# A change to a kernel

A Trainium2 kernel in raw Bass. Each change is traced through the code before it is run; then its result is given, and at the end why.

## The inputs

From the reference program:

~~~python
kernel_name = 'mk_adaln_d1_jaxref_r8_272dc4'
~~~

The reference program's inputs, by name, type and shape:

~~~text
L0_attn_x: float32 [8, 256, 256]
L0_attn_rms1_w: float32 [256]
L0_attn_rms2_w: float32 [256]
L0_attn_Wq: float32 [256, 1536]
L0_attn_Wk: float32 [256, 1536]
L0_attn_Wv: float32 [256, 3072]
L0_attn_Wa: float32 [256, 32]
L0_attn_Wb: float32 [256, 32]
L0_attn_Wg: float32 [256, 3072]
L0_attn_dt_bias: float32 [32]
L0_attn_A_log: float32 [32]
L0_attn_conv_q_w: float32 [1536, 4]
L0_attn_conv_k_w: float32 [1536, 4]
L0_attn_conv_v_w: float32 [3072, 4]
L0_attn_gnorm_w: float32 [96]
L0_attn_Wo: float32 [3072, 256]
L0_attn_W1: float32 [256, 704]
L0_attn_W3: float32 [256, 704]
L0_attn_W2: float32 [704, 256]
L0_ffn_gate_w: float32 [256, 8]
L0_ffn_w1: float32 [8, 256, 128]
L0_ffn_b1: float32 [8, 128]
L0_ffn_w2: float32 [8, 128, 256]
L0_ffn_b2: float32 [8, 256]
L0_ffn_shared_w1: float32 [256, 256]
L0_ffn_shared_b1: float32 [256]
L0_ffn_shared_w2: float32 [256, 256]
L0_ffn_shared_b2: float32 [256]
L0_c: float32 [8, 256]
L0_wmod: float32 [256, 1536]
~~~

## The kernel

This version passes the check below. Parts that the changes do not touch are left out, as marked.

~~~python
from contextlib import ExitStack
import concourse.bass as bass
from concourse import mybir
F32 = mybir.dt.float32
BF16 = mybir.dt.bfloat16
U32 = mybir.dt.uint32
ALU = mybir.AluOpType
ACT = mybir.ActivationFunctionType
AX_X = mybir.AxisListType.X
B, T, D = 8, 256, 256
H, DK, DV = 32, 48, 96
TAPS = 4
INTER = 704
E, HID = 8, 128
SH = 2 * HID
P = 128
KT = D // P
CH = T // P
QH = 4
NQ = H // QH
# ... lines 21 to 23 left out
STEPS = NQ * B
U = CH * QH
LEVELS = 7
REFINE = 2
NB = 3
TILES = B * T // P
GT = 4
GROUPS = TILES // GT
GTOK = GT * P
MT = (INTER + P - 1) // P
RMS_EPS = 1e-5
L2_EPS = 1e-6
ATANH = [1.0 / (2 * k + 1) for k in range(9)]
C_ID, C_MASK, C_HEAD, C_IOTA = 0, P, P * (1 + LEVELS), P * (1 + LEVELS) + 2
C_COLS = C_IOTA + E
def wait(eng, sem, value):
    if not (isinstance(value, int) and value <= 0):
        eng.wait_ge(sem, value)
def wait_apart(eng, sem, value, passed):
    if isinstance(value, int):
        wait(eng, sem, value)
    else:
        eng.wait_ge(sem, value)
        eng.sem_inc(passed, 1)
def groups(eng, turn):
    turn(0)
    with eng.Fori(1, GROUPS) as g:
        turn(g)
class Chain:
    def __init__(self, eng, sem, turn=0, per=0):
        self.eng, self.sem, self.base, self.per, self.n = eng, sem, turn * per, per, 0
    def link(self, ins):
        self.n += 1
        ins.then_inc(self.sem, 1)
        self.eng.wait_ge(self.sem, self.base + self.n)
    def add(self, ins):
        self.n += 1
        ins.then_inc(self.sem, 1)
    def sync(self):
        self.eng.wait_ge(self.sem, self.base + self.n)
    def sync_apart(self, passed):
        wait_apart(self.eng, self.sem, self.base + self.n, passed)
    def close(self):
        assert self.n == self.per, (self.n, self.per)
def bc(ap, axis, n):
    v = ap.unsqueeze(axis)
    shape = list(v.shape)
    shape[axis] = n
    return v.broadcast_to(shape)
def prepare(nc, A, mem, scr):
    with ExitStack() as ctx:
        sb = lambda name, shape, dt=F32: ctx.enter_context(nc.sbuf_tensor("p1_" + name, shape, dt))
        sem = lambda name: ctx.enter_context(nc.semaphore("p1_" + name))
        ps = ctx.enter_context(nc.psum_tensor("p1_ps", [P, 8, 512], F32))
        x1 = sb("x1", [P, TILES, D])
        modb = sb("modb", [P, B, 2 * D])
# ... lines 80 to 82 left out
        mod = sb("mod", [B, 6 * D])
# ... lines 84 to 89 left out
        st = sb("st", [P, GT, 6])
        mv = sb("mv", [P, GT, 2])
        var = sb("var", [P, GT])
        rstd = sb("rstd", [P, GT])
        ss = sb("ss", [P, GT])
        ms = sb("ms", [P, GT])
        rr = sb("rr", [P, GT])
        nh = sb("nh", [P, GT])
        sq = sb("sq", [P, GT, D])
        hn = sb("hn", [P, GT, D])
        tmp = {n: sb("t_" + n, [P, GTOK]) for n in ("z", "u", "m", "zz", "z2", "p", "q", "a", "b", "bc", "zero", "zb")}
        ld, ldx, mod_st, modb_ld, scr_st = (sem(n) for n in ("ld", "ldx", "mod_st", "modb_ld", "scr_st"))
        c_silu, mod_ps, mod_ok = (sem(n) for n in ("c_silu", "mod_ps", "mod_ok"))
        dve, half_ok = (sem(n) for n in ("dve", "half_ok"))
        var_ok, rstd_ok, h0_ok, ss_ok, ms_ok, rr_ok, hn_ok, tr_ps, ht_ok = (
            sem(n) for n in ("var_ok", "rstd_ok", "h0_ok", "ss_ok", "ms_ok", "rr_ok", "hn_ok", "tr_ps", "ht_ok"))
        z_ps, absz_ok, u_ok, sp_ok, a_ok, eb_ok, beta_ok, bt_ps, bcum_ok = (
            sem(n) for n in ("z_ps", "absz_ok", "u_ok", "sp_ok", "a_ok", "eb_ok", "beta_ok", "bt_ps", "bcum_ok"))
        acts, done, late, passed, passed_pool = (sem(n) for n in ("acts", "done", "late", "passed", "passed_pool"))
# ... lines 109 to 139 left out
        def _(pe):
# ... lines 141 to 147 left out
            def turn(g):
                pe.wait_ge(hn_ok, (g + 1) * GT)
                wait(pe, ht_ok, g * KT)
                for k in range(KT):
                    for j in range(GT):
                        last = pe.transpose(ps[:, 3 + k, j * P:(j + 1) * P], hn[:, j, k * P:(k + 1) * P],
                                            mem["const"][:, C_ID:C_ID + P])
                    last.then_inc(tr_ps, 1)
# ... lines 156 to 170 left out
        def _(pool):
            pool.memset(nh[:], -0.5).then_inc(half_ok, 1)
            pool.wait_ge(half_ok, 1)
            def turn(g):
                wait_apart(pool, var_ok, g + 1, passed_pool)
                pool.tensor_tensor(rstd[:], var[:], nh[:], ALU.pow).then_inc(rstd_ok, 1)
                wait_apart(pool, ms_ok, g + 1, passed_pool)
                pool.tensor_tensor(rr[:], ms[:], nh[:], ALU.pow).then_inc(rr_ok, 1)
            groups(pool, turn)
        @block.scalar
        def _(act):
            act.wait_ge(ld, 16 * NLD)
            act.activation(cs[:], ct[:], ACT.Silu).then_inc(c_silu, 1)
            def turn(g):
                act.wait_ge(h0_ok, (g + 1) * 2)
                for j in range(GT):
                    act.activation(sq[:, j, :], mem["acc"][:, g * GT + j, :], ACT.Square,
                                   accum_out=ss[:, j:j + 1]).then_inc(ss_ok, 1)
                for k in range(KT):
                    act.wait_ge(tr_ps, g * KT + k + 1)
                    act.activation(mem["hT"][:, k, bass.ts(g, GTOK)], ps[:, 3 + k, :], ACT.Copy,
                                   scale=w1c[:, k:k + 1]).then_inc(ht_ok, 1)
# ... lines 193 to 201 left out
        def _(v):
# ... lines 203 to 222 left out
            def turn(g):
                c = Chain(v, done, g, 3 * GT + 2)
                acc = mem["acc"]
                for j in range(GT):
                    c.add(v.bn_stats(st[:, j, :], x1[:, g * GT + j, :]))
                c.sync_apart(passed)
                for j in range(GT):
                    c.add(v.bn_aggr(mv[:, j, :], st[:, j, :]))
                c.sync()
                v.tensor_scalar(var[:], mv[:, :, 1], RMS_EPS, None, ALU.add).then_inc(var_ok, 1)
                v.wait_ge(rstd_ok, g + 1)
                for j in range(GT):
                    c.add(v.tensor_scalar(acc[:, g * GT + j, :], x1[:, g * GT + j, :], mv[:, j, 0:1], rstd[:, j:j + 1],
                                          ALU.subtract, ALU.mult))
                c.sync()
                for half, op in ((1, ALU.mult), (0, ALU.add)):
                    for b2 in range(2):
                        v2 = acc[:, bass.ds(g * GT + 2 * b2, 2), :]
                        ins = v.tensor_tensor(v2, v2, bc(modb[:, g * 2 + b2, half * D:(half + 1) * D], 1, 2), op)
                        if half:
                            c.add(ins)
                        else:
                            ins.then_inc(h0_ok, 1)
                    c.sync()
                v.wait_ge(ss_ok, (g + 1) * GT)
                v.tensor_scalar(ms[:], ss[:], 1.0 / D, RMS_EPS, ALU.mult, ALU.add).then_inc(ms_ok, 1)
                v.wait_ge(rr_ok, g + 1)
                wait(v, tr_ps, g * KT)
                for j in range(GT):
                    v.tensor_scalar(hn[:, j, :], acc[:, g * GT + j, :], rr[:, j:j + 1], None, ALU.mult).then_inc(hn_ok, 1)
                c.close()
# ... lines 254 to 277 left out
                v.tensor_tensor_scan(t["bc"][:, n * P:(n + 1) * P], t["a"][:, n * P:(n + 1) * P],
                                     t["zero"][:, n * P:(n + 1) * P], 1.0, ALU.mult, ALU.add).then_inc(bcum_ok, 1)
            v.wait_ge(bt_ps, 1)
            for j in range(GT):
                out = mem["beta"][:].rearrange("p (q g a) (c h) -> p a c g q h", q=NQ, g=GROUPS, c=CH)[:, j // 2, j % 2]
                src = ps[:, 2, j * P:(j + 1) * P].rearrange("p (g q h) -> p g q h", g=GROUPS, q=NQ)
                c.add(v.tensor_copy(out, src))
            c.sync()
def delta_rule(nc, A, mem, scr):
    with ExitStack() as ctx:
        sb = lambda name, shape, dt=F32: ctx.enter_context(nc.sbuf_tensor("dr_" + name, shape, dt))
        sem = lambda name: ctx.enter_context(nc.semaphore("dr_" + name))
        ps = ctx.enter_context(nc.psum_tensor("dr_ps", [P, 8, 512], F32))
# ... lines 291 to 331 left out
        half = sb("half", [P, U])
# ... lines 333 to 341 left out
        ident = const[:, C_ID:C_ID + P]
        NT = 2 * PAIRS + VT
        block = ctx.enter_context(nc.Block())
        def steps(eng, turn):
# ... lines 346 to 348 left out
            full = STEPS - 3
# ... lines 350 to 385 left out
        def _(sp):
# ... lines 387 to 407 left out
            def batch(q, b):
# ... lines 409 to 419 left out
                for side in range(2):
                    src = scr["b"][b, bass.ds(q * QH, QH), :].rearrange("(a s) t -> s a t", s=2)[side]
# ... lines 422 to 601 left out
        def _(v):
            on = {n: nothing for n in PIECES}
            def merge1(st, l, g):
# ... lines 605 to 609 left out
                v.tensor_tensor((tn if l == 0 else w16)[:, us, :], ps[:, (X0, X1)[g], :].rearrange("p (u n) -> p u n", u=QH),
                                bc(mask[:, l, :], 1, QH), ALU.mult).then_inc(s["mask_ok"], 1)
            def taps(st, n, part):
# ... lines 613 to 615 left out
                for x, t in (order[3 * part:3 * part + 3]):
# ... lines 617 to 621 left out
                    v.scalar_tensor_tensor(y[:, slot, x:T], ps[:, (A0, A1)[n % 2], off:off + T - x],
                                           cw[:, t, TAPS - 1 - x:TAPS - x], y[:, slot, x:T],
                                           ALU.mult, ALU.add).then_inc(s["tap"], 1)
            def decays(st, c):
                it, m = st
                v.wait_ge(s["a_ld"], (it + 1) * 16)
                for h in range(QH):
                    u = c * QH + h
                    v.tensor_tensor_scan(dec[:, u, :], abc[:, m, h, c * P:(c + 1) * P], ident, 0.0,
                                         ALU.mult, ALU.add).then_inc(s["dec_ok"], 1)
            def gains(st):
# ... lines 633 to 638 left out
                v.tensor_scalar(e2[:, m].rearrange("p (c h) -> p c h", c=CH), n4[:, :, 1, :], L2_EPS, DK * RMS_EPS,
                                ALU.add, ALU.mult).then_inc(s["rk"], 1)
# ... lines 641 to 643 left out
                v.tensor_tensor(gam[:, m], rkk[:], mem["beta"][:, it, :], ALU.mult).then_inc(s["gam_ok"], 1)
            def keys(st):
# ... lines 646 to 648 left out
                v.tensor_tensor(cj[:], gam[:, m, 0:QH], dec[:, 0:QH, P - 1], ALU.mult).then_inc(s["cj_ok"], 1)
                v.wait_ge(s["cj_ok"], it + 1)
                v.wait_ge(s["kt_ps"], it + 1)
                v.tensor_tensor(kg[:, m], ps[:, A1, 0:QH * 64].rearrange("p (h d) -> p h d", h=QH),
                                bc(cj[:], 2, 64), ALU.mult).then_inc(s["kg_ok"], 1)
            def decayed(st, c, side):
# ... lines 655 to 657 left out
                for a in range(PAIRS):
                    u = c * QH + 2 * a + side
                    ins = v.scalar_tensor_tensor(
                        am[:, m, u], ps[:, (A0, A1)[side], a * 2 * P:(a + 1) * 2 * P].rearrange("p (n t) -> p n t", n=2),
                        gam[:, m, u:u + 1], bc(dec[:, u, :], 1, 2), ALU.mult, ALU.mult)
                ins.then_inc(s["am_ok"], 1)
            def values(st, c):
# ... lines 665 to 667 left out
                v.tensor_tensor(rhs[:, m, c].rearrange("p (h d) -> p h d", h=QH),
                                ps[:, CX, 0:QV].rearrange("p (h d) -> p h d", h=QH),
                                bc(nrm[:, m, c * QH:(c + 1) * QH], 2, DV), ALU.mult).then_inc(s["r_ok"], 1)
            def residual(st, c, r):
                it, m = st
                v.wait_ge(s["res_ps"], (it * 2 + c) * REFINE + r + 1)
                v.tensor_tensor(r16[:], rhs[:, m, c], ps[:, CX, 0:QV], ALU.subtract).then_inc(s["rs_ok"], 1)
# ... lines 675 to 682 left out
            def ks(st):
                it, m = st
                v.wait_ge(s["ks_ps"], it + 1)
                v.tensor_tensor(rhs[:, m, 1], rhs[:, m, 1], ps[:, CX, 0:QV], ALU.subtract).then_inc(s["r1_ok"], 1)
            def mean(st, c):
# ... lines 688 to 692 left out
                v.scalar_tensor_tensor(vo[:], mso[:], 1.0 / DV, e2[:, m, c * QH:(c + 1) * QH], ALU.mult,
                                       ALU.add).then_inc(s["vo_ok"], 1)
            def gated(st, c):
                it, m = st
                v.wait_ge(s["fo_ok"], it * CH + c + 1)
                for h in range(QH):
                    hs = slice(h * DV, (h + 1) * DV)
                    v.scalar_tensor_tensor(og[:, c, hs], ps[:, CO, hs], fo[:, h:h + 1], gs[:, m, c, hs], ALU.mult,
                                           ALU.mult).then_inc(s["og_ok"], 1)
            def acc(st, c):
                it, m = st
                v.wait_ge(s["wo_ps"], it * CH + c + 1)
                at = mem["acc"][:, (it % B) * CH + c, :]
                v.tensor_tensor(at, at, ps[:, CO, 0:D], ALU.add).then_inc(s["acc_ok"], 1)
            on.update(merge1=merge1, taps=taps, decays=decays, gains=gains, keys=keys, decayed=decayed, values=values,
                      residual=residual, state_out=state, ks=ks, mean=mean, gated=gated, acc=acc)
            v.memset(wqk[:], 0.0).then_inc(s["set_ok"], 1)
            v.memset(cw[:], 0.0).then_inc(s["set_ok"], 1)
            v.memset(S[:], 0.0).then_inc(s["set_ok"], 1)
            v.memset(mso[:], 0.0).then_inc(s["acc_ok"], 1)
            v.wait_ge(s["set_ok"], 6)
            run(v, on)
        @block.scalar
        def _(act):
            on = {n: nothing for n in PIECES}
            def merge2(st, l, g):
                it, m = st
                us = slice(QH * g, QH * g + QH)
                if 0 < l < LEVELS - 1:
                    act.wait_ge(s["p2"], (it * (LEVELS - 2) + l - 1) * 2 + g + 1)
                    act.copy(tn[:, us, :], ps[:, (X2, X1)[g], :].rearrange("p (u n) -> p u n", u=QH)).then_inc(s["tn_ok"], 1)
                act.wait_ge(s["p3"], (it * LEVELS + l) * 2 + g + 1)
                dst = tf[:, m, us, :] if l == LEVELS - 1 else tt[:, us, :]
                act.copy(dst, ps[:, (X0, X2)[g], :].rearrange("p (u n) -> p u n", u=QH)).then_inc(s["tt_ok"], 1)
            def qk_(st, n):
                it, m = st
                act.wait_ge(s["qk_ps"], it * 2 + n + 1)
                wait(act, s["v_ok"], it * VT)
# ... lines 731 to 733 left out
            def qk_silu(st, n):
                it, m = st
                wait(act, s["kk_ps"], it * CH)
                wait(act, s["kqb_ok"], it * PAIRS)
# ... lines 738 to 742 left out
                wait(act, s["n_ps"], it)
# ... lines 744 to 752 left out
            def v_silu(st, n):
                it, m = st
                wait(act, s["vt_ps"], it * CH)
# ... lines 756 to 759 left out
            def gate(st, c):
                it, m = st
                act.wait_ge(s["g_ps"], it * CH + c + 1)
                wait(act, s["og_ok"], (it - NB + 1) * CH * QH)
# ... lines 764 to 769 left out
            def round_(st, c):
                it, m = st
                act.wait_ge(s["r_ok"], it * CH + 1)
                act.copy(rhs16[:, m, 0, :], rhs[:, m, 0, :]).then_inc(s["r16_ok"], 1)
            def copy_w(it, c, n):
                k = (it * 2 + c) * (REFINE + 1) + n + 1
                act.copy(w[:, c, :], ps[:, CW, 0:QV]).then_inc(s["w_ok"], 1)
# ... lines 777 to 784 left out
            def squares(st, c):
                it, m = st
                act.wait_ge(s["o_ps"], it * CH + c + 1)
                act.activation(sqo[:], ps[:, CO, 0:QV], ACT.Square).then_inc(s["sqo_ok"], 1)
            def ks(st):
                it, m = st
                act.wait_ge(s["r1_ok"], it + 1)
                act.copy(rhs16[:, m, 1, :], rhs[:, m, 1, :]).then_inc(s["r1h_ok"], 1)
# ... lines 793 to 798 left out
            on.update(merge2=merge2, qk=qk_, qk_silu=qk_silu, v=v_, v_silu=v_silu, gate=gate, negate=negate, round=round_,
                      w0=w0, delta=delta, state_out=lambda st: squares(st, 0), out=squares, ks=ks, oT=turn_out)
# ... lines 801 to 803 left out
        def _(pool):
            on = {n: nothing for n in PIECES}
            def squares(st, n):
                it, m = st
                wait_apart(pool, s["n_ps"], it, s["passed_pool"])
                wait_apart(pool, s["qk_ok"], it * 2 * PAIRS + n * PAIRS + 1, s["passed_pool"])
                pool.tensor_tensor(sq[:, 1 - n, 0, :].rearrange("p (c t) -> p c t", c=CH), qk[:, 0, :, 1 - n, :],
                                   qk[:, 0, :, 1 - n, :], ALU.mult).then_inc(s["sq_ok"], 1)
            def gains(st):
                it, m = st
                wait_apart(pool, s["nk"], it + 1, s["passed_pool"])
                pool.tensor_tensor(nrm[:, m], kk[:], half[:], ALU.pow).then_inc(s["nrm_ok"], 1)
                wait_apart(pool, s["qk_ok"], (it + 1) * 2 * PAIRS, s["passed_pool"])
                wait_apart(pool, s["b_ld"], (it + 1) * 32, s["passed_pool"])
                for a in range(PAIRS):
                    pool.tensor_tensor(kqb[:, m, a], qk[:, a, 1], bc(bcb[:, m, a, :], 1, 2), ALU.mult).then_inc(s["kqb_ok"], 1)
            def select(st, c):
                it, m = st
                us = slice(c * QH, (c + 1) * QH)
                wait_apart(pool, s["b16_c"], it * CH + c + 1, s["passed_pool"])
                pool.affine_select(b16[:, m, us, :], b16[:, m, us, :], [[0, QH], [-1, P]], ALU.not_equal, 1.0, base=0,
                                   channel_multiplier=1).then_inc(s["b16_ok"], 1)
                pool.affine_select(am[:, m, us, 0, :], am[:, m, us, 0, :], [[0, QH], [-1, P]], ALU.not_equal, 1.0, base=0,
                                   channel_multiplier=1).then_inc(s["ia_ok"], 1)
            def scale(st, c):
                it, m = st
                wait_apart(pool, s["vo_ok"], it * CH + c + 1, s["passed_pool"])
                pool.tensor_tensor(fo[:], vo[:], nhalf[:], ALU.pow).then_inc(s["fo_ok"], 1)
            on.update(qk_silu=squares, gains=gains, negate=select, mean=scale)
            pool.memset(half[:], 0.5).then_inc(s["set_ok"], 1)
            pool.memset(nhalf[:], -0.5).then_inc(s["set_ok"], 1)
            pool.memset(vo[:], 1.0).then_inc(s["set_ok"], 1)
            pool.wait_ge(s["set_ok"], 6)
            run(pool, on)
def experts(nc, A, mem, scr):
    with ExitStack() as ctx:
        sb = lambda name, shape, dt=F32: ctx.enter_context(nc.sbuf_tensor("ex_" + name, shape, dt))
        sem = lambda name: ctx.enter_context(nc.semaphore("ex_" + name))
        ps = ctx.enter_context(nc.psum_tensor("ex_ps", [P, 8, 512], F32))
        W1 = sb("W1", [P, KT, INTER])
        W3 = sb("W3", [P, KT, INTER])
        W2 = sb("W2", [P, MT, D])
        w2c = sb("w2c", [P, KT])
        gate_w = sb("gate_w", [P, KT, E])
        ew1 = sb("ew1", [P, KT, E, HID])
        eb1 = sb("eb1", [P, E])
        ew2 = sb("ew2", [P, E, D])
        b2 = sb("b2", [E + 1, D])
# ... lines 852 to 866 stand in the diff
        top = sb("top", [P, GT, E])
        idx = sb("idx", [P, GT, E], U32)
        idf = sb("idf", [P, GT, 2])
        dl = sb("dl", [P, GT])
        ed = sb("ed", [P, GT])
        pr = sb("pr", [P, GT, 2])
        g2 = sb("g2", [P, GT, E])
        gates = sb("gates", [P, GT, 16])
        gT9 = sb("gT9", [E + 1, GTOK])
# ... lines 876 to 1087 stand in the diff
                v.tensor_tensor(dl[:], top[:, :, 1], top[:, :, 0], ALU.subtract).then_inc(s["dl_ok"], 1)
                for j in range(GT):
                    c.add(v.max_index(idx[:, j, :], top[:, j, :], lg[:, j, :]))
                c.sync()
                c.link(v.tensor_copy(idf[:], idx[:, :, 0:2]))
                v.wait_ge(s["ed_ok"], g + 1)
                c.link(v.tensor_scalar(dl[:], ed[:], 1.0, None, ALU.add))
                c.link(v.reciprocal(pr[:, :, 0], dl[:]))
                c.link(v.tensor_tensor(pr[:, :, 1], pr[:, :, 0], ed[:], ALU.mult))
                for j in range(GT):
                    for n, dst in ((0, gates[:, j, 0:E]), (1, g2[:, j, :])):
                        c.add(v.tensor_scalar(dst, const[:, C_IOTA:C_IOTA + E], idf[:, j, n:n + 1], pr[:, j, n:n + 1],
                                              ALU.is_equal, ALU.mult))
                c.sync()
                v.tensor_tensor(gates[:, :, 0:E], gates[:, :, 0:E], g2[:], ALU.add).then_inc(s["gates_ok"], 1)
                v.wait_ge(s["y0_ps"], g + 1)
                wait(v, s["out_st"], g * 16)
                v.tensor_copy(yo[:].rearrange("p (n j) d -> p n (j d)", n=2), ps[:, 6:8, :]).then_inc(s["y0_ok"], 1)
                v.wait_ge(s["y0_ok"], g + 1)
                for e in range(E):
                    v.wait_ge(s["e_ps"], g * E + e + 1)
                    if e:
                        v.wait_ge(s["e_ok"], (g * E + e) * GT)
                    for j in range(GT):
                        v.scalar_tensor_tensor(yo[:, j, :], ps[:, 2 * (e % 2) + j // 2, (j % 2) * D:(j % 2 + 1) * D],
                                               gates[:, j, e:e + 1], yo[:, j, :], ALU.mult, ALU.add).then_inc(s["e_ok"], 1)
# ... lines 1114 to 1125 stand in the diff
        mem = {
            "const": sb("const", [P, C_COLS]),
            "id16": sb("id16", [P, P], BF16),
            "mask": sb("mask", [P, LEVELS, P], BF16),
            "acc": sb("acc", [P, TILES, D]),
            "hT": sb("hT", [P, KT, B * T]),
            "beta": sb("beta", [P, STEPS, U]),
        }
        scr = {
            "mod": nc.dram_tensor("scr_mod", (B, 6 * D), F32, kind="Internal").ap(),
            "a": nc.dram_tensor("scr_a", (B, H, T), F32, kind="Internal").ap(),
            "b": nc.dram_tensor("scr_b", (B, H, P), F32, kind="Internal").ap(),
        }
        prepare(nc, A, mem, scr)
        delta_rule(nc, A, mem, scr)
        experts(nc, A, mem, scr)
def constants():
    import numpy as np
    c = np.zeros((P, C_COLS), np.float32)
    i = np.arange(P)
    c[:, C_ID:C_ID + P] = np.eye(P)
    for l in range(LEVELS):
        size = 1 << l
        same = i[:, None] // (2 * size) == i[None, :] // (2 * size)
        other = i[:, None] // size != i[None, :] // size
        c[:, C_MASK + l * P:C_MASK + (l + 1) * P] = (same & other) | (i[:, None] == i[None, :])
    c[0:64, C_HEAD] = 1.0
    c[64:128, C_HEAD + 1] = 1.0
    c[:, C_IOTA:C_IOTA + E] = np.arange(E)
    return c
_ATTN = ["x", "rms1_w", "rms2_w", "Wq", "Wk", "Wv", "Wa", "Wb", "Wg", "dt_bias", "A_log", "conv_q_w", "conv_k_w",
         "conv_v_w", "gnorm_w", "Wo", "W1", "W3", "W2"]
_FFN = ["gate_w", "w1", "b1", "w2", "b2", "shared_w1", "shared_b1", "shared_w2", "shared_b2"]
def kernel(**inputs):
# ... lines 1160 to 1164 left out
    host = {n: np.asarray(inputs[full]) for n, full in named.items()}
    host["c"] = host["c"].T.reshape(KT, P, B).transpose(1, 0, 2)
    host["b1"] = host["b1"].T
    for n in ("rms1_w", "rms2_w", "shared_b1"):
# ... lines 1169 to 1172 left out
    A = {n: nc.dram_tensor("in_" + n, a.shape, mybir.dt.from_np(a.dtype), kind="ExternalInput").ap()
         for n, a in host.items()}
    A["out"] = nc.dram_tensor("out", (B, T, D), F32, kind="ExternalOutput").ap()
    adaln_block(nc, A)
    r = run_bass_kernel_spmd(nc, [{"in_" + n: a for n, a in host.items()}], core_ids=[0])
    return r.results[0]["out"]
~~~

## The check

Each version is built for the chip and then run in the instruction-level simulator with its race detector on. The run must end, and the outputs must be finite and agree with the reference within bounds. A version can fail by a data race, a semaphore race, a deadlock, NaN or inf, wrong values, a read of memory that it has not written, or a refusal by the build. The simulator fills memory that was never written with NaN and refuses most reads of bytes that still belong to an earlier tile.

## Change 1, to the kernel above

~~~diff
--- before.py
+++ after.py
@@ -852,15 +852,17 @@
         sw1 = sb("sw1", [P, KT, SH])
         sb1 = sb("sb1", [P, SH // P])
         sw2 = sb("sw2", [P, SH // P, D])
-        modb = sb("modb", [P, 2, 4, D])
-        xg = sb("xg", [P, GT, D])
+        modb = sb("modb", [P, 2, 2, 4, D])
+        xg = sb("xg", [P, 2, GT, D])
         x2 = sb("x2", [P, GT, D])
-        hn = sb("hn", [P, GT, D])
+        hn1 = sb("hn1", [P, GT, D])
+        hn2 = sb("hn2", [P, GT, D])
         sq = sb("sq", [P, GT, D])
         ss, ms, rr, nh, var, rstd = (sb(n, [P, GT]) for n in ("ss", "ms", "rr", "nh", "var", "rstd"))
         st = sb("st", [P, GT, 6])
         mv = sb("mv", [P, GT, 2])
         fT = sb("fT", [P, KT, GTOK])
+        xT = sb("xT", [P, KT, GTOK])
         s1 = sb("s1", [P, 2, GTOK])
         gT = sb("gT", [P, MT, GTOK])
         lg = sb("lg", [P, GT, E])
@@ -876,212 +878,284 @@
         shT = sb("shT", [P, SH // P, GTOK])
         he = sb("he", [P, 2, GTOK])
         yo = sb("yo", [P, GT, D])
-        names = """ld x_ld mod_ld out_st set_ok ss_ok ms_ok rr_ok hn_ok tr_ps fT_ok h1_ps s1_ok gT_ok o2_ps x2_ok
-            var_ok rstd_ok lg_ps dl_ok ed_ok gates_ok gt_ps gt9_ok sh_ps shT_ok he_ps he_ok y0_ps y0_ok e_ps e_ok out_ok
-            chain passed passed_pool passed_sp""".split()
+        names = """f_ld w2_ld m_ld x_ld mod_ld out_st set_ok ss_ok ms_ok rr_ok hn1_ok t1_ps fT_ok h1_ps s1_ok gT_ok o2_ps x2_ok
+            var_ok rstd_ok hn2_ok t2_ps xT_ok lg_ps dl_ok ed_ok gates_ok gt_ps gt9_ok sh_ps shT_ok he_ps he_ok y0_ps y0_ok
+            e_ps e_ok out_ok chain passed passed_pool""".split()
         s = {n: sem(n) for n in names}
         const = mem["const"]
         ident = const[:, C_ID:C_ID + P]
         acc = mem["acc"]
         SLOTS = SH // P
-        LDS = 15
         block = ctx.enter_context(nc.Block())
         @block.sync
         def _(sp):
             k_of = lambda ap: ap.rearrange("(k p) n -> p k n", k=KT)
             full = (INTER // P) * P
-            loads = [(W1[:], k_of(A["W1"])), (W3[:], k_of(A["W3"])),
-                     (W2[:, 0:MT - 1, :], A["W2"][0:full, :].rearrange("(t p) n -> p t n", p=P)),
-                     (W2[0:INTER - full, MT - 1, :], A["W2"][full:INTER, :]),
-                     (w2c[:], A["rms2_w"]),
-                     (gate_w[:], k_of(A["gate_w"]))]
+            x_v = A["x"].rearrange("b (c p) d -> p (b c) d", p=P)
+            o_v = A["out"].rearrange("b (c p) d -> p (b c) d", p=P)
+            def tokens(g):
+                sp.dma_start(modb[:, g % 2], scr["mod"][2 * g:2 * g + 2, 2 * D:6 * D].rearrange("b (n d) -> b n d", n=4)
+                             .partition_broadcast(P)).then_inc(s["mod_ld"], 16)
+                sp.dma_start(xg[:, g % 2], x_v[:, g * GT:(g + 1) * GT, :]).then_inc(s["x_ld"], 16)
+            for dst, src in ((w2c[:], A["rms2_w"]), (W1[:], k_of(A["W1"])), (W3[:], k_of(A["W3"]))):
+                sp.dma_start(dst, src).then_inc(s["f_ld"], 16)
+            for dst, src in ((W2[:, 0:MT - 1, :], A["W2"][0:full, :].rearrange("(t p) n -> p t n", p=P)),
+                             (W2[0:INTER - full, MT - 1, :], A["W2"][full:INTER, :])):
+                sp.dma_start(dst, src).then_inc(s["w2_ld"], 16)
+            tokens(0)
+            loads = [(gate_w[:], k_of(A["gate_w"])), (sw1[:], k_of(A["shared_w1"])), (sb1[:], A["shared_b1"])]
             for k in range(KT):
                 loads.append((ew1[:, k], A["w1"][:, k * P:(k + 1) * P, :].rearrange("e p h -> p e h")))
-            loads += [(eb1[:], A["b1"]), (ew2[:], A["w2"].rearrange("e h d -> h e d")),
+            loads += [(eb1[:], A["b1"]), (sw2[:], A["shared_w2"].rearrange("(t p) d -> p t d", p=P)),
                       (b2[0:E, :], A["b2"]), (b2[E:E + 1, :], A["shared_b2"].rearrange("(a d) -> a d", a=1)),
-                      (sw1[:], k_of(A["shared_w1"])), (sb1[:], A["shared_b1"]),
-                      (sw2[:], A["shared_w2"].rearrange("(t p) d -> p t d", p=P))]
-            assert len(loads) == LDS
+                      (ew2[:], A["w2"].rearrange("e h d -> h e d"))]
+            assert len(loads) == 10
             for dst, src in loads:
-                sp.dma_start(dst, src).then_inc(s["ld"], 16)
-            x_v = A["x"].rearrange("b (c p) d -> p (b c) d", p=P)
-            o_v = A["out"].rearrange("b (c p) d -> p (b c) d", p=P)
-            def turn(g):
-                wait_apart(sp, s["out_ok"], g, s["passed_sp"])
-                sp.dma_start(modb[:], scr["mod"][bass.ds(g * 2, 2), 2 * D:6 * D].rearrange("b (n d) -> b n d", n=4)
-                             .partition_broadcast(P)).then_inc(s["mod_ld"], 16)
-                sp.dma_start(xg[:], x_v[:, bass.ts(g, GT), :]).then_inc(s["x_ld"], 16)
-                wait_apart(sp, s["out_ok"], g + 1, s["passed_sp"])
-                sp.dma_start(o_v[:, bass.ts(g, GT), :], yo[:]).then_inc(s["out_st"], 16)
-            groups(sp, turn)
+                sp.dma_start(dst, src).then_inc(s["m_ld"], 16)
+            tokens(1)
+            for g in range(GROUPS):
+                sp.wait_ge(s["out_ok"], g + 1)
+                sp.dma_start(o_v[:, g * GT:(g + 1) * GT, :], yo[:]).then_inc(s["out_st"], 16)
+                if g + 2 < GROUPS:
+                    tokens(g + 2)
             sp.wait_ge(s["out_st"], 16 * GROUPS)
         @block.tensor
         def _(pe):
-            pe.wait_ge(s["ld"], 16 * LDS)
-            def turn(g):
-                def transposes(n):
-                    pe.wait_ge(s["hn_ok"], (g * 2 + n + 1) * GT)
-                    for k in range(KT):
-                        for j in range(GT):
-                            last = pe.transpose(ps[:, k, j * P:(j + 1) * P], hn[:, j, k * P:(k + 1) * P], ident)
-                        last.then_inc(s["tr_ps"], 1)
-                    pe.wait_ge(s["fT_ok"], (g * 2 + n + 1) * KT)
-                wait(pe, s["e_ok"], g * E * GT)
-                transposes(0)
-                for m in range(MT):
+            def transposes(bank, src, ready):
+                for k in range(KT):
+                    for j in range(GT):
+                        last = pe.transpose(ps[:, bank + k, j * P:(j + 1) * P], src[:, j, k * P:(k + 1) * P], ident)
+                    last.then_inc(ready, 1)
+            def rows(g):
+                pe.wait_ge(s["hn1_ok"], (g + 1) * GT)
+                wait(pe, s["e_ok"], ((g - 2) * E + E - 1) * GT)
+                transposes(0, hn1, s["t1_ps"])
+            def up(g, ms_):
+                for m in ms_:
                     M = min(P, INTER - m * P)
-                    if m >= 2:
+                    if m == 0:
+                        pe.wait_ge(s["fT_ok"], (g + 1) * KT)
+                        wait(pe, s["e_ok"], (g - 1) * E * GT)
+                    elif m == 1:
+                        wait(pe, s["he_ok"], (g - 1) * E)
+                    else:
                         pe.wait_ge(s["gT_ok"], g * MT + m - 1)
-                    else:
-                        wait(pe, s["he_ok"], g * E)
                     for n, wt in enumerate((W1, W3)):
                         for k in range(KT):
                             last = pe.matmul(ps[0:M, 2 + 2 * (m % 2) + n, :], wt[:, k, m * P:m * P + M], fT[:, k, :],
                                              start=(k == 0), stop=(k == KT - 1))
                         last.then_inc(s["h1_ps"], 1)
-                pe.wait_ge(s["gT_ok"], (g + 1) * MT)
-                wait(pe, s["y0_ok"], g)
-                for j in range(GT):
+            def down(g, half):
+                if half == 0:
+                    pe.wait_ge(s["gT_ok"], (g + 1) * MT)
+                    wait(pe, s["y0_ok"], g)
+                for j in (2 * half, 2 * half + 1):
                     for m in range(MT):
                         M = min(P, INTER - m * P)
                         last = pe.matmul(ps[:, 6 + j // 2, (j % 2) * D:(j % 2 + 1) * D], gT[0:M, m, j * P:(j + 1) * P],
                                          W2[0:M, m, :], start=(m == 0), stop=(m == MT - 1))
-                    if j % 2:
-                        last.then_inc(s["o2_ps"], 1)
-                transposes(1)
+                last.then_inc(s["o2_ps"], 1)
+            def normed(g):
+                pe.wait_ge(s["hn2_ok"], (g + 1) * GT)
+                if g + 1 < GROUPS:
+                    pe.wait_ge(s["fT_ok"], (g + 2) * KT)
+                else:
+                    pe.wait_ge(s["e_ok"], g * E * GT)
+                transposes(0, hn2, s["t2_ps"])
+            def logits(g):
+                pe.wait_ge(s["xT_ok"], (g + 1) * KT)
+                if g + 1 < GROUPS:
+                    pe.wait_ge(s["gT_ok"], (g + 1) * MT + MT - 1)
                 for j in range(GT):
                     for k in range(KT):
-                        last = pe.matmul(ps[:, 2, j * E:(j + 1) * E], fT[:, k, j * P:(j + 1) * P], gate_w[:, k, :],
+                        last = pe.matmul(ps[:, 2, j * E:(j + 1) * E], xT[:, k, j * P:(j + 1) * P], gate_w[:, k, :],
                                          start=(k == 0), stop=(k == KT - 1))
                 last.then_inc(s["lg_ps"], 1)
+            def shared(g):
+                if g + 1 < GROUPS:
+                    pe.wait_ge(s["gT_ok"], (g + 2) * MT)
+                else:
+                    wait(pe, s["he_ok"], g * E)
                 for n in range(SLOTS):
                     for k in range(KT):
-                        last = pe.matmul(ps[:, 4 + n, :], sw1[:, k, n * P:(n + 1) * P], fT[:, k, :],
+                        last = pe.matmul(ps[:, 4 + n, :], sw1[:, k, n * P:(n + 1) * P], xT[:, k, :],
                                          start=(k == 0), stop=(k == KT - 1))
                     last.then_inc(s["sh_ps"], 1)
+            def hidden(g, e):
+                if e < 2:
+                    pe.wait_ge(s["shT_ok"], g * SLOTS + e + 1)
+                else:
+                    pe.wait_ge(s["he_ok"], g * E + e - 1)
+                for k in range(KT):
+                    last = pe.matmul(ps[:, 4 + e % 2, :], ew1[:, k, e, :], xT[:, k, :], start=(k == 0), stop=(k == KT - 1))
+                last.then_inc(s["he_ps"], 1)
+            def gate_rows(g):
                 pe.wait_ge(s["gates_ok"], g + 1)
                 for j in range(GT):
                     last = pe.transpose(ps[0:E + 1, 3, j * P:(j + 1) * P], gates[:, j, 0:E + 1], ident)
                 last.then_inc(s["gt_ps"], 1)
-                def hidden(e):
-                    if e < 2:
-                        pe.wait_ge(s["shT_ok"], g * SLOTS + e + 1)
-                    else:
-                        pe.wait_ge(s["he_ok"], g * E + e - 1)
-                    for k in range(KT):
-                        last = pe.matmul(ps[:, 4 + e % 2, :], ew1[:, k, e, :], fT[:, k, :], start=(k == 0),
-                                         stop=(k == KT - 1))
-                    last.then_inc(s["he_ps"], 1)
-                hidden(0)
-                pe.wait_ge(s["shT_ok"], (g + 1) * SLOTS)
+            def shared_out(g):
+                pe.wait_ge(s["x2_ok"], (g + 1) * 2)
+                for j in range(GT):
+                    for n in range(SLOTS):
+                        pe.matmul(ps[:, 6 + j // 2, (j % 2) * D:(j % 2 + 1) * D], shT[:, n, j * P:(j + 1) * P], sw2[:, n, :],
+                                  start=(n == 0), stop=False, skip_group_check=True)
+            def bias_out(g):
                 pe.wait_ge(s["gt9_ok"], g + 1)
-                pe.wait_ge(s["x2_ok"], (g + 1) * 2)
-                for j in range(GT):
-                    out = ps[:, 6 + j // 2, (j % 2) * D:(j % 2 + 1) * D]
-                    for n in range(SLOTS):
-                        pe.matmul(out, shT[:, n, j * P:(j + 1) * P], sw2[:, n, :], start=(n == 0), stop=False)
-                    last = pe.matmul(out, gT9[:, j * P:(j + 1) * P], b2[:], start=False, stop=True)
+                for j in range(GT):
+                    last = pe.matmul(ps[:, 6 + j // 2, (j % 2) * D:(j % 2 + 1) * D], gT9[:, j * P:(j + 1) * P], b2[:],
+                                     start=False, stop=True, skip_group_check=True)
                 last.then_inc(s["y0_ps"], 1)
-                for e in range(E):
+            def out(g, e):
+                pe.wait_ge(s["he_ok"], g * E + e + 1)
+                if e >= 2:
+                    pe.wait_ge(s["e_ok"], (g * E + e - 1) * GT)
+                for j in range(GT):
+                    last = pe.matmul(ps[:, 2 * (e % 2) + j // 2, (j % 2) * D:(j % 2 + 1) * D],
+                                     he[:, e % 2, j * P:(j + 1) * P], ew2[:, e, :], start=True, stop=True)
+                last.then_inc(s["e_ps"], 1)
+            rows(0)
+            pe.wait_ge(s["f_ld"], 16 * 3)
+            up(0, range(MT))
+            pe.wait_ge(s["w2_ld"], 16 * 2)
+            for g in range(GROUPS):
+                down(g, 0)
+                if g + 1 < GROUPS:
+                    rows(g + 1)
+                down(g, 1)
+                if g + 1 < GROUPS:
+                    up(g + 1, range(MT - 1))
+                normed(g)
+                if g + 1 < GROUPS:
+                    up(g + 1, [MT - 1])
+                if g == 0:
+                    pe.wait_ge(s["m_ld"], 16 * 10)
+                logits(g)
+                shared(g)
+                hidden(g, 0)
+                hidden(g, 1)
+                shared_out(g)
+                gate_rows(g)
+                out(g, 0)
+                bias_out(g)
+                for e in range(1, E):
                     if e + 1 < E:
-                        hidden(e + 1)
-                    pe.wait_ge(s["he_ok"], g * E + e + 1)
-                    if e >= 2:
-                        pe.wait_ge(s["e_ok"], (g * E + e - 1) * GT)
-                    for j in range(GT):
-                        last = pe.matmul(ps[:, 2 * (e % 2) + j // 2, (j % 2) * D:(j % 2 + 1) * D],
-                                         he[:, e % 2, j * P:(j + 1) * P], ew2[:, e, :], start=True, stop=True)
-                    last.then_inc(s["e_ps"], 1)
-            groups(pe, turn)
+                        hidden(g, e + 1)
+                    out(g, e)
         @block.gpsimd
         def _(pool):
+            def root(g):
+                pool.wait_ge(s["ms_ok"], g + 1)
+                pool.tensor_tensor(rr[:], ms[:], nh[:], ALU.pow).then_inc(s["rr_ok"], 1)
             pool.memset(nh[:], -0.5).then_inc(s["set_ok"], 1)
             pool.wait_ge(s["set_ok"], 1)
-            def turn(g):
-                wait_apart(pool, s["ms_ok"], g + 1, s["passed_pool"])
-                pool.tensor_tensor(rr[:], ms[:], nh[:], ALU.pow).then_inc(s["rr_ok"], 1)
+            root(0)
+            for g in range(GROUPS):
+                if g + 1 < GROUPS:
+                    root(g + 1)
                 for n in range(2):
-                    wait_apart(pool, s["var_ok"], g * 2 + n + 1, s["passed_pool"])
+                    pool.wait_ge(s["var_ok"], g * 2 + n + 1)
                     pool.tensor_tensor(rstd[:, 2 * n:2 * n + 2], var[:, 2 * n:2 * n + 2], nh[:, 2 * n:2 * n + 2],
                                        ALU.pow).then_inc(s["rstd_ok"], 1)
-            groups(pool, turn)
         @block.scalar
         def _(act):
-            act.wait_ge(s["ld"], 16 * LDS)
-            def turn(g):
+            def squares(g):
                 wait(act, s["ms_ok"], g)
                 for j in range(GT):
                     act.activation(sq[:, j, :], acc[:, g * GT + j, :], ACT.Square, accum_out=ss[:, j:j + 1]).then_inc(s["ss_ok"], 1)
+            def rows(g):
                 for k in range(KT):
-                    act.wait_ge(s["tr_ps"], g * 2 * KT + k + 1)
+                    act.wait_ge(s["t1_ps"], g * KT + k + 1)
                     act.activation(fT[:, k, :], ps[:, k, :], ACT.Copy, scale=w2c[:, k:k + 1]).then_inc(s["fT_ok"], 1)
-                for m in range(MT):
+            def up(g, ms_):
+                for m in ms_:
                     M = min(P, INTER - m * P)
                     act.wait_ge(s["h1_ps"], (g * MT + m) * 2 + 1)
-                    if m >= 2:
-                        act.wait_ge(s["gT_ok"], g * MT + m - 1)
+                    wait(act, s["gT_ok"], g * MT + m - 1)
                     act.activation(s1[0:M, m % 2, :], ps[0:M, 2 + 2 * (m % 2), :], ACT.Silu).then_inc(s["s1_ok"], 1)
-                for k in range(KT):
-                    act.wait_ge(s["tr_ps"], g * 2 * KT + KT + k + 1)
-                    act.copy(fT[:, k, :], ps[:, k, :]).then_inc(s["fT_ok"], 1)
+            def moe(g):
                 act.wait_ge(s["dl_ok"], g + 1)
                 act.activation(ed[:], dl[:], ACT.Exp).then_inc(s["ed_ok"], 1)
                 for n in range(SLOTS):
                     act.wait_ge(s["sh_ps"], g * SLOTS + n + 1)
                     act.activation(shT[:, n, :], ps[:, 4 + n, :], ACT.Gelu, bias=sb1[:, n:n + 1]).then_inc(s["shT_ok"], 1)
-                act.wait_ge(s["gt_ps"], g + 1)
-                act.copy(gT9[:], ps[0:E + 1, 3, :]).then_inc(s["gt9_ok"], 1)
-                for e in range(E):
+                def hidden(e):
                     act.wait_ge(s["he_ps"], g * E + e + 1)
                     if e >= 2:
                         act.wait_ge(s["e_ps"], g * E + e - 1)
                     act.activation(he[:, e % 2, :], ps[:, 4 + e % 2, :], ACT.Gelu, bias=eb1[:, e:e + 1]).then_inc(s["he_ok"], 1)
-            groups(act, turn)
+                hidden(0)
+                hidden(1)
+                act.wait_ge(s["gt_ps"], g + 1)
+                act.copy(gT9[:], ps[0:E + 1, 3, :]).then_inc(s["gt9_ok"], 1)
+                for e in range(2, E):
+                    hidden(e)
+            squares(0)
+            act.wait_ge(s["f_ld"], 16 * 3)
+            rows(0)
+            up(0, range(MT))
+            squares(1)
+            act.wait_ge(s["m_ld"], 16 * 10)
+            for g in range(GROUPS):
+                if g + 1 < GROUPS:
+                    rows(g + 1)
+                    up(g + 1, range(MT - 1))
+                for k in range(KT):
+                    act.wait_ge(s["t2_ps"], g * KT + k + 1)
+                    act.copy(xT[:, k, :], ps[:, k, :]).then_inc(s["xT_ok"], 1)
+                if g + 1 < GROUPS:
+                    up(g + 1, [MT - 1])
+                moe(g)
+                if g + 2 < GROUPS:
+                    squares(g + 2)
         @block.vector
         def _(v):
-            v.memset(gates[:], 1.0)
-            def turn(g):
-                c = Chain(v, s["chain"], g, CHAIN_EX)
+            c = Chain(v, s["chain"])
+            def rows(g):
                 v.wait_ge(s["ss_ok"], (g + 1) * GT)
                 v.tensor_scalar(ms[:], ss[:], 1.0 / D, RMS_EPS, ALU.mult, ALU.add).then_inc(s["ms_ok"], 1)
                 v.wait_ge(s["rr_ok"], g + 1)
-                for j in range(GT):
-                    v.tensor_scalar(hn[:, j, :], acc[:, g * GT + j, :], rr[:, j:j + 1], None, ALU.mult).then_inc(s["hn_ok"], 1)
+                wait(v, s["t1_ps"], g * KT)
+                for j in range(GT):
+                    v.tensor_scalar(hn1[:, j, :], acc[:, g * GT + j, :], rr[:, j:j + 1], None, ALU.mult).then_inc(s["hn1_ok"], 1)
+            def up(g):
                 for m in range(MT):
                     M = min(P, INTER - m * P)
                     v.wait_ge(s["s1_ok"], g * MT + m + 1)
                     v.wait_ge(s["h1_ps"], (g * MT + m) * 2 + 2)
                     v.tensor_tensor(gT[0:M, m, :], s1[0:M, m % 2, :], ps[0:M, 3 + 2 * (m % 2), :], ALU.mult).then_inc(s["gT_ok"], 1)
-                for n in range(2):
-                    js = range(2 * n, 2 * n + 2)
-                    v2 = x2[:, 2 * n:2 * n + 2, :]
-                    v.wait_ge(s["o2_ps"], g * 2 + n + 1)
-                    c.link(v.tensor_tensor(v2, acc[:, bass.ds(g * GT + 2 * n, 2), :],
-                                           ps[:, 6 + n, :].rearrange("p (j d) -> p j d", j=2), ALU.add))
-                    v.wait_ge(s["mod_ld"], (g + 1) * 16)
-                    c.link(v.tensor_tensor(v2, v2, bc(modb[:, n, 0, :], 1, 2), ALU.mult))
-                    v.wait_ge(s["x_ld"], (g + 1) * 16)
-                    v.tensor_tensor(v2, v2, xg[:, 2 * n:2 * n + 2, :], ALU.add).then_inc(s["x2_ok"], 1)
-                    v.wait_ge(s["x2_ok"], g * 2 + n + 1)
-                    for j in js:
-                        c.add(v.bn_stats(st[:, j, :], x2[:, j, :]))
-                    c.sync_apart(s["passed"])
-                    for j in js:
-                        c.add(v.bn_aggr(mv[:, j, :], st[:, j, :]))
-                    c.sync()
-                    v.tensor_scalar(var[:, 2 * n:2 * n + 2], mv[:, 2 * n:2 * n + 2, 1], RMS_EPS, None,
-                                    ALU.add).then_inc(s["var_ok"], 1)
-                    v.wait_ge(s["rstd_ok"], g * 2 + n + 1)
-                    for j in js:
-                        c.add(v.tensor_scalar(hn[:, j, :], x2[:, j, :], mv[:, j, 0:1], rstd[:, j:j + 1], ALU.subtract,
-                                              ALU.mult))
-                    c.sync()
-                    v2 = hn[:, 2 * n:2 * n + 2, :]
-                    c.link(v.tensor_tensor(v2, v2, bc(modb[:, n, 2, :], 1, 2), ALU.mult))
-                    v.tensor_tensor(v2, v2, bc(modb[:, n, 1, :], 1, 2), ALU.add).then_inc(s["hn_ok"], 2)
+            def normed(g, n):
+                js = range(2 * n, 2 * n + 2)
+                mb = modb[:, g % 2, n]
+                v2 = x2[:, 2 * n:2 * n + 2, :]
+                v.wait_ge(s["o2_ps"], g * 2 + n + 1)
+                c.link(v.tensor_tensor(v2, acc[:, g * GT + 2 * n:g * GT + 2 * n + 2, :],
+                                       ps[:, 6 + n, :].rearrange("p (j d) -> p j d", j=2), ALU.add))
+                v.wait_ge(s["mod_ld"], (g + 1) * 16)
+                c.link(v.tensor_tensor(v2, v2, bc(mb[:, 0, :], 1, 2), ALU.mult))
+                v.wait_ge(s["x_ld"], (g + 1) * 16)
+                v.tensor_tensor(v2, v2, xg[:, g % 2, 2 * n:2 * n + 2, :], ALU.add).then_inc(s["x2_ok"], 1)
+                v.wait_ge(s["x2_ok"], g * 2 + n + 1)
+                for j in js:
+                    c.add(v.bn_stats(st[:, j, :], x2[:, j, :]))
+                c.sync()
+                for j in js:
+                    c.add(v.bn_aggr(mv[:, j, :], st[:, j, :]))
+                c.sync()
+                v.tensor_scalar(var[:, 2 * n:2 * n + 2], mv[:, 2 * n:2 * n + 2, 1], RMS_EPS, None,
+                                ALU.add).then_inc(s["var_ok"], 1)
+                v.wait_ge(s["rstd_ok"], g * 2 + n + 1)
+                wait(v, s["t2_ps"], g * KT)
+                for j in js:
+                    c.add(v.tensor_scalar(hn2[:, j, :], x2[:, j, :], mv[:, j, 0:1], rstd[:, j:j + 1], ALU.subtract,
+                                          ALU.mult))
+                c.sync()
+                v2 = hn2[:, 2 * n:2 * n + 2, :]
+                c.link(v.tensor_tensor(v2, v2, bc(mb[:, 2, :], 1, 2), ALU.mult))
+                v.tensor_tensor(v2, v2, bc(mb[:, 1, :], 1, 2), ALU.add).then_inc(s["hn2_ok"], 2)
+            def moe(g):
                 v.wait_ge(s["lg_ps"], g + 1)
-                c.add(v.tensor_copy(lg[:], ps[:, 2, 0:GT * E].rearrange("p (j e) -> p j e", j=GT)))
-                c.sync_apart(s["passed"])
+                c.link(v.tensor_copy(lg[:], ps[:, 2, 0:GT * E].rearrange("p (j e) -> p j e", j=GT)))
                 for j in range(GT):
                     c.add(v.max(top[:, j, :], lg[:, j, :]))
                 c.sync()
@@ -1114,12 +1188,20 @@
                 v.wait_ge(s["e_ok"], (g + 1) * E * GT)
                 for n in range(2):
                     v2 = yo[:, 2 * n:2 * n + 2, :]
-                    c.add(v.tensor_tensor(v2, v2, bc(modb[:, n, 3, :], 1, 2), ALU.mult))
+                    c.add(v.tensor_tensor(v2, v2, bc(modb[:, g % 2, n, 3, :], 1, 2), ALU.mult))
                 c.sync()
                 v.tensor_tensor(yo[:], yo[:], x2[:], ALU.add).then_inc(s["out_ok"], 1)
-                c.close()
-            groups(v, turn)
-CHAIN_EX = 41
+            c.link(v.memset(gates[:], 1.0))
+            rows(0)
+            up(0)
+            for g in range(GROUPS):
+                if g + 1 < GROUPS:
+                    rows(g + 1)
+                normed(g, 0)
+                normed(g, 1)
+                if g + 1 < GROUPS:
+                    up(g + 1)
+                moe(g)
 def adaln_block(nc, A):
     with ExitStack() as ctx:
         sb = lambda name, shape, dt=F32: ctx.enter_context(nc.sbuf_tensor(name, shape, dt))
~~~

### Trace

1. The hunks in order.
 - Buffers: `modb` and `xg` gain a slot axis of 2, `hn` splits into `hn1`/`hn2`, and `xT` is new beside `fT`.
 - Semaphores: `ld` splits into `f_ld`, `w2_ld`, `m_ld`; `tr_ps` into `t1_ps`/`t2_ps`; `hn_ok` into `hn1_ok`/`hn2_ok`; `xT_ok` is new.
 - SP: loads are reordered, `tokens(0)` and `tokens(1)` are prefetched, and stores are unrolled.
 - PE: row transposes and up-projection of group g+1 move among the work of group g. The `y0` accumulation splits into `shared_out` and `bias_out` on banks 6 and 7.
 - Pool, ACT and DVE: each is unrolled to match. `CHAIN_EX` goes, and `Chain` runs with base 0.

2. Sizes: MT = 6, KT = 2, GT = 4, GROUPS = 4, E = 8. Added per partition: `modb` 8 KiB, `xg` 4 KiB, `hn` 4 KiB, `xT` 4 KiB, about 20 KiB. Named large pieces of `experts`: `W1`+`W3` 11264 B, `W2` 6144, `ew1` 8192, `ew2` 8192, `modb` 16384, `xg` 8192, `x2`/`hn1`/`hn2`/`sq`/`yo` 20480, `fT`/`xT` 8192, `gT` 12288, `s1`/`shT`/`he` 12288, plus small ones. With `acc` 16384, `hT` 16384 and `beta`, the sum stays well below the 208 KiB that the Trainium skill's SBUF page calls usable. Space closes.

3. Does the new order deadlock? PE runs `rows(0)`, `up(0)`, `down(0,0)`, `rows(1)`, `down(0,1)`, `up(1,0..4)`, `normed(0)`, `up(1,[5])`. ACT runs `squares(0)`, `rows(0)`, `up(0)`, `squares(1)`, `rows(1)`, `up(1,0..4)`, the `xT` copies, `up(1,[5])`, `moe(0)`. DVE runs `rows(0)`, `up(0)`, `rows(1)`, `normed(0,0)`, `normed(0,1)`, `up(1)`, `moe(0)`. `rows(1)` on PE needs `hn1_ok` 8, whose DVE work needs `ss_ok` 8 from `squares(1)`. `normed(0,1)` needs `o2_ps` 2, issued before `up(1)`. Pool's `root(1)` precedes its `var_ok` 1 wait, as on DVE. For g = 3 the guards skip group 4. No cycle appears.

4. Are banks 0 and 1 free for `rows(g+1)`? Its wait is `((g - 1) * E + E - 1) * GT`; for g = 1 that is 28, which is experts 0 to 6 of group 0, and expert 6 is the last one on banks 0/1. `normed` on PE waits `fT_ok` (g+2)*2, so ACT has read the row transposes; `logits` waits `xT_ok` before `out(g,0)` reuses these banks. In the last group `normed(3)` waits `e_ok` 96. Closed.

5. Banks 2 to 5. `up(1)` m = 0 waits `e_ok` 0 (skipped, nothing older); `up(2)` waits 32, all of group 0. m = 1 of `up(2)` waits `he_ok` 8. For m ≥ 2, `gT_ok` g*6+m-1 means item m-2 is consumed. `logits(0)` waits `gT_ok` 11, so m = 4 of group 1 has left banks 2/3; `shared(0)` waits 12, so m = 5 has left banks 4/5. `hidden` for e = 0 and 1 waits `shT_ok` 1 and 2. The bank 2 logits are read before `gates_ok`, the bank 3 gate rows before `gt9_ok`, and both waits precede `out(g,1)`.

6. SBUF reuse. `s1` slot 0 at g = 1, m = 0 waits `gT_ok` 5, item 4 of group 0, its last user. `gT` of group 1 is written after `h1_ps` 14, which PE issues after both halves of `down(0)`. `hn1` waits `t1_ps` and `hn2` waits `t2_ps`. `xT` is rewritten after `t2_ps` of the next group, behind every `hidden` of the previous one on PE. `gates` gets ones from the linked memset, so column 8 is defined before `gate_rows`. Each weight is read after its full load count.

7. Is `mod_ld` sound? `tokens(0)` and `tokens(1)` both add 16 to `mod_ld`, and `sp.dma_start` for the second has no wait on the first. `v.wait_ge(s["mod_ld"], (g + 1) * 16)` at g = 0 asks for 16. The Trainium skill's DMA page says two DMAs in flight sharing one semaphore can fill the count early, since increments come per SDMA engine. `x_ld` has the same shape. This is a real exposure: a semaphore race is possible. Ten loads lie between the two on SP's queue, so an actual mix-up is unlikely in a run; whether the detector orders transfers of one queue is not shown.

8. Now banks 6/7 after the split. `shared_out(0)` waits `x2_ok` 2, so the down-projection has been read. Its matmuls run:
 - j = 0, bank 6, columns 0..255: n = 0 with `start=True`, n = 1 with `start=False`.
 - j = 1, bank 6, columns 256..511: n = 0 with `start=True`, n = 1 with `start=False`.
 - j = 2 and 3 do the same on bank 7.
 Then `out(0,0)` touches banks 0/1, and `bias_out(0)` issues `start=False` at j = 0..3. Does j = 0 still accumulate?

9. The Trainium skill's PSUM page says a first matmul clears the written bits over the whole 2 KiB bank in the quadrants it writes, without clearing data. The matmul writes 128 rows, all four quadrants. So j = 1's `start=True` clears the bits of columns 0..255, which j = 0 had set. Its own writes set bits only for 256..511. The `bias_out` matmul for j = 0 then finds clear bits and overwrites. For j = 1 the bits are set and it adds. Bank 7 repeats this: j = 2 is overwritten and j = 3 is right.

10. Could the old code share this? There each j issued both shared matmuls and the bias matmul before the next j's start, so nothing remained open when the bank was cleared. The new `skip_group_check=True` silences an open-group check; it does not restore bits. `down` still finishes each j before the next start.

11. Effect: `ps[:, 6:8, :]` holds only gates times `b2` plus shared bias for j = 0 and 2, and `yo` copies it. The term shT·sw2 disappears for half of every group's tokens. The values are finite and the loss is that of a whole shared expert, scaled by the modulation.

12. Ranking: the lost partial sums occur on every schedule and every group. The shared DMA semaphores of step 7 are a possible fault that depends on how queued transfers are ordered. The forecast is wrong values, with a semaphore race as the alternative.

Verdict before the run: it gives wrong values (chance of passing: 7 in 100).

### Result

The version failed with a semaphore race.

~~~text
SemaphoreRace: DVE (I-46136) waits for semaphore $199 ex_mod_ld >= 16, which can be met by SP (I-45074) (incremented it to 16) and also by SP (I-45086) (incremented it to 32): on hardware the wait may pass after either.
~~~

## Trying a fix

Step 7 found it: SP I-45074 and I-45086 are the `mod_ld` loads of `tokens(0)` and `tokens(1)`, reaching 16 and 32, and DVE I-46136 asks 16. `x_ld` repeats it. Each slot needs its own counts. Step 9's cleared PSUM bits are mended too.

~~~diff
--- before.py
+++ after.py
@@ -879,5 +879,5 @@
         he = sb("he", [P, 2, GTOK])
         yo = sb("yo", [P, GT, D])
-        names = """f_ld w2_ld m_ld x_ld mod_ld out_st set_ok ss_ok ms_ok rr_ok hn1_ok t1_ps fT_ok h1_ps s1_ok gT_ok o2_ps x2_ok
+        names = """f_ld w2_ld m_ld x_ld0 x_ld1 mod_ld0 mod_ld1 out_st set_ok ss_ok ms_ok rr_ok hn1_ok t1_ps fT_ok h1_ps s1_ok gT_ok o2_ps x2_ok
             var_ok rstd_ok hn2_ok t2_ps xT_ok lg_ps dl_ok ed_ok gates_ok gt_ps gt9_ok sh_ps shT_ok he_ps he_ok y0_ps y0_ok
             e_ps e_ok out_ok chain passed passed_pool""".split()
@@ -896,6 +896,6 @@
             def tokens(g):
                 sp.dma_start(modb[:, g % 2], scr["mod"][2 * g:2 * g + 2, 2 * D:6 * D].rearrange("b (n d) -> b n d", n=4)
-                             .partition_broadcast(P)).then_inc(s["mod_ld"], 16)
-                sp.dma_start(xg[:, g % 2], x_v[:, g * GT:(g + 1) * GT, :]).then_inc(s["x_ld"], 16)
+                             .partition_broadcast(P)).then_inc(s[f"mod_ld{g % 2}"], 16)
+                sp.dma_start(xg[:, g % 2], x_v[:, g * GT:(g + 1) * GT, :]).then_inc(s[f"x_ld{g % 2}"], 16)
             for dst, src in ((w2c[:], A["rms2_w"]), (W1[:], k_of(A["W1"])), (W3[:], k_of(A["W3"]))):
                 sp.dma_start(dst, src).then_inc(s["f_ld"], 16)
@@ -1000,5 +1000,5 @@
                     for n in range(SLOTS):
                         pe.matmul(ps[:, 6 + j // 2, (j % 2) * D:(j % 2 + 1) * D], shT[:, n, j * P:(j + 1) * P], sw2[:, n, :],
-                                  start=(n == 0), stop=False, skip_group_check=True)
+                                  start=(n == 0 and j % 2 == 0), stop=False, skip_group_check=True)
             def bias_out(g):
                 pe.wait_ge(s["gt9_ok"], g + 1)
@@ -1132,7 +1132,7 @@
                 c.link(v.tensor_tensor(v2, acc[:, g * GT + 2 * n:g * GT + 2 * n + 2, :],
                                        ps[:, 6 + n, :].rearrange("p (j d) -> p j d", j=2), ALU.add))
-                v.wait_ge(s["mod_ld"], (g + 1) * 16)
+                v.wait_ge(s[f"mod_ld{g % 2}"], (g // 2 + 1) * 16)
                 c.link(v.tensor_tensor(v2, v2, bc(mb[:, 0, :], 1, 2), ALU.mult))
-                v.wait_ge(s["x_ld"], (g + 1) * 16)
+                v.wait_ge(s[f"x_ld{g % 2}"], (g // 2 + 1) * 16)
                 v.tensor_tensor(v2, v2, xg[:, g % 2, 2 * n:2 * n + 2, :], ALU.add).then_inc(s["x2_ok"], 1)
                 v.wait_ge(s["x2_ok"], g * 2 + n + 1)
~~~

`tokens(2)` and `tokens(3)` follow `out_ok` 1 and 2, hence DVE's slot waits for 16; no later increment can meet them. In `shared_out` only even j clears a bank; odd j overwrites where bits are clear, and `bias_out` adds to all four. Two more semaphores should fit. The remaining risks are another race hidden by the first message and the simulator's treatment of the odd j without `start`. Chance of passing: 82 in 100.

The patched version failed with a data race.

~~~text
RaceCondition: Single-core race (core 0)
WRITE(ex_x2) without proper synchronization with prior op READ(ex_x2) which is DVE instruction #5548, but this WRITE is only synchronized with DVE instructions through #5547.
Prior Instruction I-46609 : DVE TensorTensor wait:S[ex_chain]>=124 out=[dt.float32@ex_yo_set:[[1024, 128], [1, 1024]]] in=[dt.float32@ex_yo_set:[[1024, 128], [1, 1024]], dt.float32@ex_x2_set:[[1024, 128], [1, 1024]]] op=AluOpType.add  update:S[ex_out_ok]++1
Current Instruction I-46611 : DVE TensorTensor wait:S[ex_o2_ps]>=7 out=[dt.float32@ex_x2_set:[[1024, 128], [1, 512]]] in=[dt.float32@acc_set+3072:[[4096, 128], [1, 512]], dt.float32@ex_ps_set+3072:[[4096, 128], [1, 512]]] op=AluOpType.add  update:S[ex_chain]++1
~~~

### A second try, on top of the first

The semaphore race is gone, and a data race that it hid now shows. DVE I-46609 (#5548) is the last add of `moe(2)`, reading `x2` and adding to `out_ok`. I-46611 waits `o2_ps` 7, so it is `normed(3, 0)`, writing `x2`; its waits cover DVE only through #5547. In earlier turns `rows(g + 1)` stands between: its `ms_ok` comes after that add, Pool answers with `rr_ok`, and DVE waits for it. At g = 3 the guard of change 1 skips `rows(4)`, while PE's `o2_ps` 7 needs nothing of that add. The old turn always ran this round trip through Pool. The repair has to order the `x2` write after the add. `out_ok` already counts exactly that add, so a wait for g in `normed` supplies it.

~~~diff
--- before.py
+++ after.py
@@ -1129,4 +1129,5 @@
                 mb = modb[:, g % 2, n]
                 v2 = x2[:, 2 * n:2 * n + 2, :]
+                wait(v, s["out_ok"], g)
                 v.wait_ge(s["o2_ps"], g * 2 + n + 1)
                 c.link(v.tensor_tensor(v2, acc[:, g * GT + 2 * n:g * GT + 2 * n + 2, :],
~~~

At g = 3 DVE waits `out_ok` 3, which I-46609 supplies, before it rewrites `x2`. The wait is skipped at g = 0, and afterwards asks only for adds DVE has issued, so it cannot deadlock. DVE alone raises `out_ok`, and the next increment follows the wait. The rest of group 3 has not been seen to run: `moe(3)` without `up(4)` starts behind `lg_ps`, which PE raises after `hn2_ok`. The values, including the changed `start` flags, remain the main risk. Chance of passing: 85 in 100.

The patched version passed the check.

The run confirms that the three mends together pass; it tested neither the `start` flags nor the `x_ld` split alone, and the patched version was not run on a chip. The slot counts, the single bank clear and `out_ok` cure the faults and keep prefetch and interleaving. At g = 1 and 2, and for n = 1, the new wait is redundant.

## Why change 1 failed

For `mod_ld` the rule is the one in step 7's page: issue order on a queue does not order completion. The old `turn` protected these lines by `wait_apart(sp, s["out_ok"], g, s["passed_sp"])` before each group's loads. A chip is exposed too: that page records stale data from exactly such sharing (this kernel not run).

The second fault has its own rule: the checker counts an earlier compute instruction of the same engine, here DVE, as finished only through a semaphore wait or an explicit drain. Program order alone does not satisfy it, so a compute instruction's rewrite of a buffer that a compute instruction read last needs a wait that leads back to that read, or, where the same engine does both as here, an explicit drain between them.

The trace in hindsight. Step 7 found the pair, then discounted it: "an actual mix-up is unlikely in a run; whether the detector orders transfers of one queue is not shown". The page cited there already says completion is not FIFO per issuing engine, and no printed wait separates the two loads. Step 12 then called it merely possible and ranked it below a numerical loss, though values are compared only if the run ends.

Steps 8 to 11 stand on the PSUM page: j = 1's start clears the bits of j = 0. The patched version does not have that fault, since `start=(n == 0 and j % 2 == 0)` clears each bank once; the old flags never reached a comparison of values.

Step 6 went through the SBUF buffers and skipped `x2`, and the first try's patch did too. The place to look was the last group, where the guards drop `rows` and with it a wait that other orders leaned on. The second run showed that the checker objects.

To carry over. When a change prefetches a second DMA onto a semaphore, check for every wait below the full total that the next DMA on it is issued after that wait, or after the increments that the wait counts. Loads queued between the two give no order. Where a guard skips a stage in the last turn, check which orders rested on that stage's waits.
